# Field-interaction recommender: compressed pairwise interaction layers and a ReLU top tower

A Trainium2 kernel in raw Bass, and a series of changes to it. Each change is traced through the code, then its result is given.

The kernel scores 1024 rows as 32 "pairs" of 32 rows, in hand-synchronized instruction streams, one per engine. GpSimd gathers embedding rows; VectorE transposes them, splits them into three bf16 parts and forms field products in `prod`; TensorE spreads fields, contracts products with `w1s` and builds gram matrices; ScalarE moves PSUM results to SBUF; the sync queue makes shifted copies inside `left`. All grams and all later stages share the two banks of `ps_gram`, and `order` numbers every use of them through `use`. TensorE adds one to `bank_full` for each use and ScalarE one to `bank_read` for each evacuation, so use c takes bank c % 2 once use c - 2 has been read. After every eight pairs a tail runs the `kept`, `sum2`, `top1`, `top2` and `top3` stages for a quarter of the batch.

## The inputs

The reference program's inputs, by name, type and shape:

~~~text
dense_ctx: float32 [1024, 16]
ids: int32 [1024, 39]
tbl_0: float32 [1000, 32]
tbl_1: float32 [1250, 32]
tbl_2: float32 [1000, 32]
tbl_3: float32 [1250, 32]
tbl_4: float32 [1000, 32]
tbl_5: float32 [1250, 32]
tbl_6: float32 [12500, 32]
tbl_7: float32 [1000, 32]
tbl_8: float32 [12500, 32]
tbl_9: float32 [12500, 32]
tbl_10: float32 [12500, 32]
tbl_11: float32 [125000, 32]
tbl_12: float32 [1250, 32]
tbl_13: float32 [1000, 32]
tbl_14: float32 [12500, 32]
tbl_15: float32 [125000, 32]
tbl_16: float32 [1250, 32]
tbl_17: float32 [1250, 32]
tbl_18: float32 [125000, 32]
tbl_19: float32 [12500, 32]
tbl_20: float32 [125000, 32]
tbl_21: float32 [125000, 32]
tbl_22: float32 [12500, 32]
tbl_23: float32 [12500, 32]
tbl_24: float32 [1250, 32]
tbl_25: float32 [1000, 32]
tbl_26: float32 [125000, 32]
tbl_27: float32 [12500, 32]
tbl_28: float32 [12500, 32]
tbl_29: float32 [12500, 32]
tbl_30: float32 [1000, 32]
tbl_31: float32 [1250, 32]
tbl_32: float32 [1000, 32]
tbl_33: float32 [1000, 32]
tbl_34: float32 [12500, 32]
tbl_35: float32 [1250, 32]
tbl_36: float32 [12500, 32]
tbl_37: float32 [1250, 32]
tbl_38: float32 [12500, 32]
W_top1: float32 [208, 512]
b_top1: float32 [512]
W_top2: float32 [512, 256]
b_top2: float32 [256]
W_top3: float32 [256, 1]
L0_rec_W1: float32 [1521, 128]
L0_rec_W2: float32 [2496, 128]
~~~

## The kernel

This version passes the check below.

~~~python
from contextlib import ExitStack
import numpy as np
import concourse.bass as bass
from concourse import mybir
from concourse.alu_op_type import AluOpType as ALU
F32 = mybir.dt.float32
BF16 = mybir.dt.bfloat16
ACT = mybir.ActivationFunctionType
B, F, D = 1024, 39, 32
K1, K2 = 128, 128
H = K1 // 2
DENSE = 16
TOP1, TOP2 = 512, 256
P = 128
Q = P // D
RPAIR = 8
NPAIR = B // (Q * RPAIR)
A = P // (Q * RPAIR)
GATHERS = -(-F // A)
FPAD = GATHERS * A
ROW_SLOTS = 6
XH_SLOTS = 8
RBLK = RPAIR // 2
NB = RBLK * P
GROUPS = 3
GF = GROUPS * F
SHIFTS = [4, 3]
RIGHTS = len(SHIFTS)
LEFTS = max(SHIFTS)
CHUNKS = sum(SHIFTS)
SHIFT_ROWS = 120
QF = Q * F
GRAM = H + F
GRUN = [3, 3, 2]
QUARTERS = 4
QPAIRS = NPAIR // QUARTERS
NQ = B // QUARTERS
I2 = -(-F // 2)
LOW = D
LOW_STEPS = LOW // 4
HIGH_STEPS = -(-(F - LOW) // 2)
KEPT_STEPS = LOW_STEPS + HIGH_STEPS
GATHER_BOUND = 5
LEAD = 2
M1, M2 = TOP1 // P, TOP2 // P
def pair_fields(p, s):
    g, i = np.divmod(np.arange(GF), F)
    return (i + s) % F, (i + CHUNKS * g + sum(SHIFTS[:p + 1]) - 1) % F
def kept_places():
    low = [(LOW * (i % 4), i // 4, i) for i in range(LOW)]
    high = [(H * ((i - LOW) % 2), LOW_STEPS + (i - LOW) // 2, i) for i in range(LOW, F)]
    return low + high
def one_hot():
    out = np.zeros((3 * F, 1 + RIGHTS, P), np.float32)
    arrays = [np.arange(P) % F] + [pair_fields(p, 0)[1] for p in range(RIGHTS)]
    for n, field in enumerate(arrays):
        for part in range(3):
            out[part * F + field, n, np.arange(len(field))] = 1.0
    return out
def dlrm_tower(nc, ids, table, one_hot_sel, identity, w1_pairs, w1_mirrored, w1_kept, w1_kept_mirrored,
               w2, w_top1, b_top1,
               w_top2, b_top2, w_top3, dense_t, out):
    with ExitStack() as ctx:
        def sb(name, shape, dt=F32):
            return ctx.enter_context(nc.sbuf_tensor(name, shape, dt))
        def pb(name, shape):
            return ctx.enter_context(nc.psum_tensor(name, shape, F32))
        def sem(name):
            return ctx.enter_context(nc.semaphore(name))
        ids_raw = sb("ids_raw", [P, NPAIR + 1, GATHERS], mybir.dt.int32)
        idx = sb("idx", [P, NPAIR, GATHERS], mybir.dt.int32)
        rows = sb("rows", [P, ROW_SLOTS, GATHERS, D])
        xh = sb("xh", [P, XH_SLOTS, RPAIR, H + FPAD])
        rest = sb("rest", [P, RPAIR, F])
        parts = sb("parts", [P, 2, RPAIR, 3, F], BF16)
        xt = sb("xt", [3 * F, 2, 2, NB], BF16)
        left = sb("left", [P, 2, LEFTS, 2, NB])
        prod = sb("prod", [GF, CHUNKS, 2, NB])
        h1t = sb("h1t", [P, 2, NB])
        xdiag = sb("xdiag", [P, 2, RPAIR, Q, F])
        gh = sb("gh", [P, I2, QPAIRS, Q, RPAIR])
        gx = sb("gx", [P, KEPT_STEPS, QPAIRS, Q, RPAIR])
        sel = sb("sel", [3 * F, 1 + RIGHTS, P], BF16)
        ident = sb("ident", [P, P])
        ident_b = sb("ident_b", [P, P], BF16)
        w1s = sb("w1s", [GF, CHUNKS, H])
        w2s = sb("w2s", [P, I2, K2])
        w1k = sb("w1k", [P, KEPT_STEPS, K1 - H])
        w1k_a = sb("w1k_a", [P, KEPT_STEPS, K1 - H])
        w1k_b = sb("w1k_b", [P, KEPT_STEPS, K1 - H])
        wt1a = sb("wt1a", [K2, TOP1])
        wt1b = sb("wt1b", [H + DENSE, TOP1])
        wt2 = sb("wt2", [P, M1, TOP2])
        wt3 = sb("wt3", [P, M2])
        bt1 = sb("bt1", [P, M1])
        bt2 = sb("bt2", [P, M2])
        z2 = sb("z2", [K2, NQ])
        z1 = sb("z1", [H + DENSE, QUARTERS, NQ])
        t1 = sb("t1", [P, M1, NQ])
        t2 = sb("t2", [P, M2, NQ])
        y = sb("y", [1, NQ])
        stage = gh[:].rearrange("p i j q r -> p (i j q r)")
        sel_raw = stage[0:3 * F, 0:(1 + RIGHTS) * P].rearrange("p (n m) -> p n m", m=P)
        w1a = stage[0:GF, NB:NB + CHUNKS * H].rearrange("p (c k) -> p c k", k=H)
        w1b = stage[0:GF, 2 * NB:2 * NB + CHUNKS * H].rearrange("p (c k) -> p c k", k=H)
        ps_left = pb("ps_left", [P, 2, NB])
        ps_right = pb("ps_right", [P, 2, NB])
        ps_main = pb("ps_main", [P, NB])
        ps_turn = pb("ps_turn", [P, NB])
        ps_gram = pb("ps_gram", [P, 2, NB])
        ps_turn_b = ps_turn[:].bitcast(BF16)
        ids_in = sem("ids_in")
        consts_in = sem("consts_in")
        weights_in = sem("weights_in")
        idx_ready = sem("idx_ready")
        gathered = [sem(f"gathered{n}") for n in range(ROW_SLOTS)]
        out_done = sem("out_done")
        diag_zeroed = sem("diag_zeroed")
        sel_ready = sem("sel_ready")
        ident_ready = sem("ident_ready")
        w1_added = sem("w1_added")
        w1_ready = sem("w1_ready")
        gx_zeroed = sem("gx_zeroed")
        w1k_ready = sem("w1k_ready")
        x_turned = sem("x_turned")
        part1_ready = sem("part1_ready")
        rest_ready = sem("rest_ready")
        part2_ready = sem("part2_ready")
        part3_ready = sem("part3_ready")
        xt_in_psum = sem("xt_in_psum")
        xt_ready = sem("xt_ready")
        diag_ready = sem("diag_ready")
        left_in_psum = sem("left_in_psum")
        left_ready = sem("left_ready")
        shifted = [[sem(f"shifted{n}_{blk}") for blk in range(2)] for n in range(2)]
        right_in_psum = sem("right_in_psum")
        prod_ready = sem("prod_ready")
        prod_used = sem("prod_used")
        h1t_ready = sem("h1t_ready")
        h1_turned = sem("h1_turned")
        h1_ready = sem("h1_ready")
        bank_full = sem("bank_full")
        bank_read = sem("bank_read")
        block = ctx.enter_context(nc.Block())
        order = []
        for j in range(NPAIR + 1):
            here = [("gram", j, k) for k in range(len(GRUN))] if j < NPAIR else []
            if j and j % QPAIRS == 0:
                quarter = j // QPAIRS - 1
                here = ([("kept", quarter), ("sum2", quarter)] + [("top1", quarter, m) for m in range(M1)] + here[:1]
                        + [("top2", quarter, m) for m in range(M2)] + here[1:] + [("top3", quarter)])
            order += here
        use = {what: n for n, what in enumerate(order)}
        weights = [(w2s[:], w2), (w1k_a[:], w1_kept), (w1k_b[:], w1_kept_mirrored),
                   (wt1a[:], w_top1[H:H + K2]), (wt1b[0:H], w_top1[0:H]), (wt1b[H:H + DENSE], w_top1[H + K2:]),
                   (wt2[:], w_top2), (wt3[:], w_top3), (bt1[:], b_top1), (bt2[:], b_top2),
                   (z1[H:H + DENSE].rearrange("d a b -> d (a b)"), dense_t)]
        @block.sync
        def _(sp):
            sp.dma_start(ids_raw[:], ids).then_inc(ids_in, 16)
            for dst, src in ((ident[:], identity), (sel_raw, one_hot_sel), (w1a, w1_pairs), (w1b, w1_mirrored)):
                sp.dma_start(dst, src).then_inc(consts_in, 16)
            for j in range(NPAIR):
                if j >= 1:
                    for dst, src in weights[2 * j - 2:2 * j]:
                        sp.dma_start(dst, src).then_inc(weights_in, 16)
                sp.wait_ge(left_ready, j + 1)
                if j >= 2:
                    sp.wait_ge(prod_ready, 2 * RIGHTS * (j - 1))
                for blk in range(2):
                    for s in range(1, LEFTS):
                        sp.dma_start(left[0:SHIFT_ROWS, j % 2, s, blk], left[s:s + SHIFT_ROWS, j % 2, 0, blk])\
                          .then_inc(shifted[j % 2][blk], 16)
        @block.gpsimd
        def _(pool):
            pool.wait_ge(idx_ready, 1)
            for j in range(NPAIR):
                slot = j % ROW_SLOTS
                if j >= ROW_SLOTS:
                    pool.wait_ge(x_turned, j - ROW_SLOTS + 1)
                for g in range(GATHERS):
                    nc.gpsimd.indirect_dma_start(
                        rows[:, slot, g, :], None, table,
                        bass.IndirectOffsetOnAxis(ap=idx[:, j, g:g + 1], axis=0)).then_inc(gathered[slot], 16)
        @block.vector
        def _(dve):
            dve.wait_ge(ids_in, 16)
            nc.vector.tensor_tensor(idx[:], ids_raw[:, 0:NPAIR], ids_raw[:, NPAIR:].broadcast_to([P, NPAIR, GATHERS]),
                                    ALU.add).then_inc(idx_ready, 1)
            nc.vector.memset(xdiag[:], 0.0).then_inc(diag_zeroed, 1)
            nc.vector.memset(gx[D:H, LOW_STEPS:], 0.0).then_inc(gx_zeroed, 1)
            dve.wait_ge(consts_in, 64)
            nc.vector.tensor_tensor(w1s[:], w1a, w1b, ALU.add).then_inc(w1_added, 1)
            dve.wait_ge(w1_added, 1)
            nc.vector.tensor_copy(w1s[0:F, SHIFTS[0] - 1, :], w1a[0:F, SHIFTS[0] - 1, :]).then_inc(w1_ready, 1)
            def turn_pair(j):
                slot = j % ROW_SLOTS
                dve.wait_ge(gathered[slot], 16 * GATHERS * (j // ROW_SLOTS + 1))
                if j >= XH_SLOTS:
                    dve.wait_ge(bank_full, use["gram", j - XH_SLOTS, 2] + 1)
                nc.vector.transpose(xh[:, j % XH_SLOTS, :, H:].rearrange("p r (g a) -> p g r a", a=A),
                                    rows[:, slot].rearrange("p g (r a) -> p g r a", a=A)).then_inc(x_turned, 1)
            def split_pair(j):
                x = xh[:, j % XH_SLOTS, :, H:GRAM]
                if j >= 2:
                    dve.wait_ge(xt_in_psum, j - 1)
                dve.wait_ge(x_turned, j + 1)
                nc.vector.tensor_copy(parts[:, j % 2, :, 0, :], x).then_inc(part1_ready, 1)
                dve.wait_ge(part1_ready, j + 1)
                nc.vector.tensor_tensor(rest[:], x, parts[:, j % 2, :, 0, :], ALU.subtract).then_inc(rest_ready, 1)
                dve.wait_ge(rest_ready, j + 1)
                nc.vector.tensor_copy(parts[:, j % 2, :, 1, :], rest[:]).then_inc(part2_ready, 1)
                dve.wait_ge(part2_ready, j + 1)
                nc.vector.tensor_tensor(parts[:, j % 2, :, 2, :], rest[:], parts[:, j % 2, :, 1, :],
                                        ALU.subtract).then_inc(part3_ready, 1)
            def products(j, p, blk):
                n = (RIGHTS * j + p) * 2 + blk
                c = sum(SHIFTS[:p])
                ns = SHIFTS[p]
                if p == 0:
                    dve.wait_ge(left_ready, j + 1)
                    dve.wait_ge(shifted[j % 2][blk], 16 * (LEFTS - 1) * (j // 2 + 1))
                dve.wait_ge(right_in_psum, n + 1)
                if j >= 1:
                    dve.wait_ge(prod_used, RIGHTS * (j - 1) + p + 1)
                nc.vector.tensor_tensor(prod[:, c:c + ns, blk, :],
                                        ps_right[0:GF, n % 2, :].unsqueeze(1).broadcast_to([GF, ns, NB]),
                                        left[0:GF, j % 2, 0:ns, blk, :], ALU.mult).then_inc(prod_ready, 1)
            for j in range(-LEAD, NPAIR):
                if j + LEAD < GATHER_BOUND:
                    turn_pair(j + LEAD)
                    split_pair(j + LEAD)
                if j == QPAIRS - 1:
                    dve.wait_ge(weights_in, 16 * len(weights))
                    nc.vector.tensor_tensor(w1k[:], w1k_a[:], w1k_b[:], ALU.add).then_inc(w1k_ready, 1)
                for p in range(RIGHTS):
                    if p == 1 and GATHER_BOUND <= j + LEAD + 1 < NPAIR:
                        turn_pair(j + LEAD + 1)
                        split_pair(j + LEAD + 1)
                    if 0 <= j + 1 < NPAIR:
                        for blk in range(2):
                            products(j + 1, p, blk)
        @block.scalar
        def _(act):
            act.wait_ge(consts_in, 64)
            nc.scalar.copy(ident_b[:], ident[:]).then_inc(ident_ready, 1)
            nc.scalar.copy(sel[:], sel_raw).then_inc(sel_ready, 1)
            def move_xt(j):
                act.wait_ge(xt_in_psum, j + 1)
                nc.scalar.copy(xt[:, j % 2].rearrange("p a b -> p (a b)"),
                               ps_turn_b[0:3 * F, 0:2 * NB]).then_inc(xt_ready, 1)
            def make_diag(j):
                if j >= 2:
                    act.wait_ge(bank_full, use["gram", j - 2, 2] + 1)
                if j == 0:
                    act.wait_ge(diag_zeroed, 1)
                act.wait_ge(x_turned, j + 1)
                for q in range(Q):
                    at = slice(q * D, (q + 1) * D)
                    done = nc.scalar.copy(xdiag[at, j % 2, :, q, :],
                                          xh[at, j % XH_SLOTS, :, H:GRAM])
                done.then_inc(diag_ready, 1)
            def move_left(j):
                act.wait_ge(left_in_psum, j + 1)
                if j >= 2:
                    act.wait_ge(prod_ready, 2 * RIGHTS * (j - 1))
                    for blk in range(2):
                        act.wait_ge(shifted[j % 2][blk], 16 * (LEFTS - 1) * (j // 2))
                nc.scalar.copy(left[:, j % 2, 0], ps_left[:]).then_inc(left_ready, 1)
            def move_h1t(j):
                act.wait_ge(prod_used, RIGHTS * (j + 1))
                if j >= 2:
                    act.wait_ge(h1_turned, j - 1)
                nc.scalar.copy(h1t[:, j % 2, :], ps_main[:]).then_inc(h1t_ready, 1)
            def move_h1(j):
                act.wait_ge(h1_turned, j + 1)
                if j >= XH_SLOTS:
                    act.wait_ge(bank_full, use["gram", j - XH_SLOTS, 2] + 1)
                dst = xh[:, j % XH_SLOTS, :, 0:H].rearrange("p (b r) k -> p r b k", b=2)
                nc.scalar.copy(dst, ps_turn[:].rearrange("p (r b k) -> p r b k", r=RBLK, b=2)).then_inc(h1_ready, 1)
            def move_gram(j, k):
                c = use["gram", j, k]
                quarter = j // QPAIRS
                if quarter == 0:
                    act.wait_ge(w1_ready, 1)
                    act.wait_ge(gx_zeroed, 1)
                else:
                    act.wait_ge(bank_full, use["sum2", quarter - 1] + 1)
                act.wait_ge(bank_full, c + 1)
                r = slice(sum(GRUN[:k]), sum(GRUN[:k + 1]))
                src = ps_gram[:, c % 2, 0:GRUN[k] * QF].rearrange("j (r q i) -> j i q r", r=GRUN[k], q=Q)
                for odd in range(2):
                    n = len(range(odd, F, 2))
                    nc.scalar.copy(gh[odd * H:(odd + 1) * H, 0:n, j % QPAIRS, :, r], src[0:H, odd::2])
                for a in range(4):
                    nc.scalar.copy(gx[a * LOW:(a + 1) * LOW, 0:LOW_STEPS, j % QPAIRS, :, r], src[H:H + LOW, a:LOW:4])
                for odd in range(2):
                    n = len(range(LOW + odd, F, 2))
                    last = nc.scalar.copy(gx[odd * H:odd * H + F, LOW_STEPS:LOW_STEPS + n, j % QPAIRS, :, r],
                                          src[H:GRAM, LOW + odd::2])
                last.then_inc(bank_read, 1)
            def move_sums(quarter):
                c = use["kept", quarter]
                act.wait_ge(bank_full, c + 1)
                for half in range(2):
                    last = nc.scalar.copy(z1[0:K1 - H, quarter, half * P:(half + 1) * P],
                                          ps_gram[half * H:(half + 1) * H, c % 2, 0:P])
                last.then_inc(bank_read, 1)
                act.wait_ge(bank_full, c + 2)
                nc.scalar.copy(z2[:], ps_gram[:, (c + 1) % 2, 0:NQ]).then_inc(bank_read, 1)
            def move_top(stage, quarter, count, dst, bias):
                if quarter == 0:
                    act.wait_ge(weights_in, 16 * len(weights))
                for m in range(count):
                    c = use[stage, quarter, m]
                    act.wait_ge(bank_full, c + 1)
                    nc.scalar.activation(dst[:, m, :], ps_gram[:, c % 2, 0:NQ], ACT.Relu,
                                         bias=bias[:, m:m + 1]).then_inc(bank_read, 1)
            def give_y(quarter):
                c = use["top3", quarter]
                act.wait_ge(bank_full, c + 1)
                if quarter >= 1:
                    act.wait_ge(out_done, 16 * quarter)
                nc.scalar.copy(y[:], ps_gram[0:1, c % 2, 0:NQ]).then_inc(bank_read, 1)
                act.wait_ge(bank_read, c + 1)
                act.dma_start(out[quarter * NQ:(quarter + 1) * NQ, :].rearrange("b o -> o b"), y[:])\
                   .then_inc(out_done, 16)
            for j in range(-LEAD, NPAIR + 2):
                gram_now = 0 <= j - 1 < NPAIR
                tail_now = (j - 1) % QPAIRS == 0 and j - 1 > 0
                quarter = (j - 1) // QPAIRS - 1
                if gram_now:
                    move_h1(j - 1)
                if 0 <= j - 2 < NPAIR:
                    move_gram(j - 2, 2)
                if (j - 2) % QPAIRS == 0 and j - 2 > 0:
                    give_y((j - 2) // QPAIRS - 1)
                if 0 <= j < NPAIR:
                    make_diag(j)
                if j + LEAD < NPAIR:
                    move_xt(j + LEAD)
                if tail_now:
                    move_sums(quarter)
                    move_top("top1", quarter, M1, t1, bt1)
                if gram_now:
                    move_gram(j - 1, 0)
                if tail_now:
                    move_top("top2", quarter, M2, t2, bt2)
                if gram_now:
                    move_gram(j - 1, 1)
                if j + LEAD < NPAIR:
                    move_left(j + LEAD)
                if 0 <= j < NPAIR:
                    move_h1t(j)
            give_y(QUARTERS - 1)
            act.wait_ge(out_done, 16 * QUARTERS)
        @block.tensor
        def _(pe):
            def turn_x(j):
                pe.wait_ge(part3_ready, j + 1)
                if j >= 1:
                    pe.wait_ge(xt_ready, j)
                if j >= LEAD + 1:
                    pe.wait_ge(h1_ready, j - LEAD)
                for r in range(RPAIR):
                    last = nc.tensor.transpose(ps_turn_b[0:3 * F, r * P:(r + 1) * P],
                                               parts[:, j % 2, r].rearrange("p a f -> p (a f)"), ident_b[:])
                last.then_inc(xt_in_psum, 1)
            def spread_left(j):
                pe.wait_ge(xt_ready, j + 1)
                if j >= 1:
                    pe.wait_ge(left_ready, j)
                for blk in range(2):
                    last = nc.tensor.matmul(ps_left[:, blk, :], sel[:, 0, :], xt[:, j % 2, blk, :],
                                            start=True, stop=True)
                last.then_inc(left_in_psum, 1)
            def spread_right(j, p, blk):
                n = (RIGHTS * j + p) * 2 + blk
                if n >= 2:
                    pe.wait_ge(prod_ready, n - 1)
                nc.tensor.matmul(ps_right[:, n % 2, :], sel[:, 1 + p, :], xt[:, j % 2, blk, :],
                                 start=True, stop=True).then_inc(right_in_psum, 1)
            def contract(j, p):
                if j == 0:
                    pe.wait_ge(w1_ready, 1)
                if p == 0 and j >= 1:
                    pe.wait_ge(h1t_ready, j)
                pe.wait_ge(prod_ready, (RIGHTS * j + p) * 2 + 2)
                for c in range(sum(SHIFTS[:p]), sum(SHIFTS[:p + 1])):
                    for blk in range(2):
                        last = nc.tensor.matmul(ps_main[blk * H:(blk + 1) * H, :], w1s[:, c, :], prod[:, c, blk, :],
                                                start=(c == 0), stop=(c == CHUNKS - 1))
                last.then_inc(prod_used, 1)
            def turn_h1(j):
                pe.wait_ge(h1t_ready, j + 1)
                pe.wait_ge(xt_ready, min(j + LEAD + 1, NPAIR))
                if j >= 1:
                    pe.wait_ge(h1_ready, j)
                for r in range(RBLK):
                    last = nc.tensor.transpose(ps_turn[:, r * P:(r + 1) * P], h1t[:, j % 2, r * P:(r + 1) * P],
                                               ident[:])
                last.then_inc(h1_turned, 1)
            def grams(j, k):
                c = use["gram", j, k]
                if k == 0:
                    pe.wait_ge(h1_ready, j + 1)
                    pe.wait_ge(diag_ready, j + 1)
                if c >= 2:
                    pe.wait_ge(bank_read, c - 1)
                for n in range(GRUN[k]):
                    r = sum(GRUN[:k]) + n
                    last = nc.tensor.matmul(ps_gram[0:GRAM, c % 2, n * QF:(n + 1) * QF],
                                            xh[:, j % XH_SLOTS, r, 0:GRAM],
                                            xdiag[:, j % 2, r].rearrange("p q i -> p (q i)"),
                                            start=True, stop=True)
                last.then_inc(bank_full, 1)
            def sums(quarter):
                c = use["kept", quarter]
                if quarter == 0:
                    pe.wait_ge(weights_in, 16 * len(weights))
                    pe.wait_ge(w1k_ready, 1)
                pe.wait_ge(bank_read, c)
                for n in range(KEPT_STEPS):
                    of = slice(0, P if n < LOW_STEPS else F if n == KEPT_STEPS - 1 else H + F)
                    for half in range(2):
                        last = nc.tensor.matmul(ps_gram[half * H:(half + 1) * H, c % 2, 0:P], w1k[of, n, :],
                                                gx[of, n, half * QPAIRS // 2:(half + 1) * QPAIRS // 2]
                                                .rearrange("k j q r -> k (j q r)"),
                                                start=(n == 0), stop=(n == KEPT_STEPS - 1))
                last.then_inc(bank_full, 1)
                for n in range(I2):
                    of = slice(0, P if 2 * n + 1 < F else H)
                    last = nc.tensor.matmul(ps_gram[:, (c + 1) % 2, 0:NQ], w2s[of, n, :],
                                            gh[of, n].rearrange("k j q r -> k (j q r)"),
                                            start=(n == 0), stop=(n == I2 - 1))
                last.then_inc(bank_full, 1)
            def top(what, rows_out, operands):
                c = use[what]
                pe.wait_ge(bank_read, c - 1)
                for n, (w, x, made_by) in enumerate(operands):
                    if use[made_by] >= c - 1:
                        pe.wait_ge(bank_read, use[made_by] + 1)
                    last = nc.tensor.matmul(ps_gram[0:rows_out, c % 2, 0:NQ], w, x,
                                            start=(n == 0), stop=(n == len(operands) - 1))
                last.then_inc(bank_full, 1)
            def top1(quarter):
                for m in range(M1):
                    at = slice(m * P, (m + 1) * P)
                    top(("top1", quarter, m), P, [(wt1b[:, at], z1[:, quarter, :], ("kept", quarter)),
                                                  (wt1a[:, at], z2[:], ("sum2", quarter))])
            def top2(quarter):
                for m in range(M2):
                    top(("top2", quarter, m), P, [(wt2[:, k, m * P:(m + 1) * P], t1[:, k, :], ("top1", quarter, k))
                                                  for k in range(M1)])
            def top3(quarter):
                top(("top3", quarter), 1, [(wt3[:, k:k + 1], t2[:, k, :], ("top2", quarter, k)) for k in range(M2)])
            pe.wait_ge(ident_ready, 1)
            pe.wait_ge(sel_ready, 1)
            for j in range(-LEAD, NPAIR + 2):
                feed = 0 <= j + 1 < NPAIR
                main = 0 <= j < NPAIR
                gram_now = 0 <= j - 1 < NPAIR
                tail_now = (j - 1) % QPAIRS == 0 and j - 1 > 0
                quarter = (j - 1) // QPAIRS - 1
                if gram_now:
                    turn_h1(j - 1)
                if main:
                    contract(j, 0)
                if feed:
                    spread_right(j + 1, 0, 0)
                if j + LEAD < NPAIR:
                    turn_x(j + LEAD)
                if feed:
                    spread_right(j + 1, 0, 1)
                if tail_now:
                    sums(quarter)
                    top1(quarter)
                if gram_now:
                    grams(j - 1, 0)
                if tail_now:
                    top2(quarter)
                if gram_now:
                    grams(j - 1, 1)
                if j + LEAD < NPAIR:
                    spread_left(j + LEAD)
                if main:
                    contract(j, 1)
                if feed:
                    spread_right(j + 1, 1, 0)
                    spread_right(j + 1, 1, 1)
                if gram_now:
                    grams(j - 1, 2)
                if tail_now:
                    top3(quarter)
def kernel(**inputs):
    from concourse import bacc
    from concourse.bass_utils import run_bass_kernel_spmd
    nc = bacc.Bacc("TRN2", target_bir_lowering=False, num_devices=1)
    arrays = {}
    def give(name, a):
        a = np.ascontiguousarray(a)
        arrays[name] = a
        return nc.dram_tensor(name, a.shape, mybir.dt.from_np(a.dtype), kind="ExternalInput").ap()
    tables = [np.asarray(inputs[f"tbl_{f}"]) for f in range(F)]
    fields = np.minimum(np.arange(FPAD), F - 1)
    ids = np.asarray(inputs["ids"])[:, fields].reshape(NPAIR, Q, RPAIR, GATHERS, A)
    ids = ids.transpose(1, 2, 4, 0, 3).reshape(P, NPAIR, GATHERS)
    start = np.concatenate([[0], np.cumsum([len(t) for t in tables])]).astype(np.int32)[fields]
    start = np.tile(start.reshape(GATHERS, A).T, (Q * RPAIR, 1))
    ids = np.concatenate([ids, start[:, None]], axis=1)
    w1 = np.asarray(inputs["L0_rec_W1"]).reshape(F, F, K1)
    forward = np.zeros((GF, CHUNKS, H), w1.dtype)
    mirrored = np.zeros((GF, CHUNKS, H), w1.dtype)
    for p in range(RIGHTS):
        for s in range(SHIFTS[p]):
            i, j = pair_fields(p, s)
            c = sum(SHIFTS[:p]) + s
            forward[:, c], mirrored[:, c] = w1[i, j, 0:H], w1[j, i, 0:H]
    forward[(GROUPS - 1) * F:, sum(SHIFTS[:RIGHTS - 1])] = 0
    mirrored[(GROUPS - 1) * F:, sum(SHIFTS[:RIGHTS - 1])] = 0
    w2 = np.asarray(inputs["L0_rec_W2"]).reshape(F, H, K2)
    w2_rows = np.zeros((P, I2, K2), w2.dtype)
    for odd in range(2):
        n = len(range(odd, F, 2))
        w2_rows[odd * H:(odd + 1) * H, :n] = w2[odd::2].transpose(1, 0, 2)
    kept = np.zeros((2, P, KEPT_STEPS, K1 - H), w1.dtype)
    for at, n, i in kept_places():
        kept[0, at:at + i + 1, n] = w1[i, :i + 1, H:]
        kept[1, at:at + i, n] = w1[:i, i, H:]
    out = nc.dram_tensor("out", (B, 1), F32, kind="ExternalOutput").ap()
    dlrm_tower(
        nc, give("ids", ids), give("table", np.concatenate(tables)), give("one_hot", one_hot()), give("identity", np.eye(P, dtype=np.float32)),
        give("w1_pairs", forward), give("w1_mirrored", mirrored),
        give("w1_kept", kept[0]), give("w1_kept_mirrored", kept[1]), give("w2", w2_rows),
        give("w_top1", np.asarray(inputs["W_top1"])),
        give("b_top1", np.asarray(inputs["b_top1"]).reshape(M1, P).T),
        give("w_top2", np.asarray(inputs["W_top2"]).reshape(M1, P, TOP2).transpose(1, 0, 2)),
        give("b_top2", np.asarray(inputs["b_top2"]).reshape(M2, P).T),
        give("w_top3", np.asarray(inputs["W_top3"]).reshape(M2, P).T),
        give("dense_t", np.asarray(inputs["dense_ctx"]).T), out)
    return run_bass_kernel_spmd(nc, [arrays], core_ids=[0]).results[0]["out"]
~~~

## The check

Each version is built for the chip and then run in the instruction-level simulator with its race detector on. The run must end, and the outputs must be finite and agree with the reference within bounds. A version can fail by a data race (a PSUM bank conflict among them), a semaphore race, a deadlock, NaN or inf, wrong values, a read of memory that it has not written, or a refusal by the build. The simulator fills memory that was never written with NaN and refuses most reads of bytes that still belong to an earlier tile.

## Change 1, to the kernel above

~~~diff
--- before.py
+++ after.py
@@ -350,6 +350,8 @@
                     move_gram(j - 1, 1)
                 if j + LEAD < NPAIR:
                     move_left(j + LEAD)
+                if tail_now:
+                    move_top("top2", quarter, M2, t2, bt2)
                 if 0 <= j < NPAIR:
                     move_h1t(j)
             give_y(QUARTERS - 1)
@@ -474,7 +476,6 @@
                     spread_right(j + 1, 0, 1)
                 if tail_now:
                     sums(quarter)
-                    top1(quarter)
                 if gram_now:
                     grams(j - 1, 0)
                 if tail_now:
@@ -483,6 +484,8 @@
                     grams(j - 1, 1)
                 if j + LEAD < NPAIR:
                     spread_left(j + LEAD)
+                if tail_now:
+                    top2(quarter)
                 if main:
                     contract(j, 1)
                 if feed:
~~~

The tensor block loses its `top1(quarter)` call and gains a second `top2(quarter)` after `spread_left`, while the scalar block gains a second `move_top("top2", ...)` after `move_left`. Two things are to be checked: whether every `bank_full` count that `move_top` waits for is supplied by the matmuls `use` assigns to it, and whether `t1` holds the current quarter's `top1` results when `top2` reads it.

For the first tail, `order` numbers the grams of eight pairs 0 to 23, then `kept` 24, `sum2` 25, `top1` 26 to 29, `("gram", 8, 0)` 30 and `top2` 31 and 32. In iteration `j = 9`, `sums(quarter)` brings `bank_full` to 26. The tensor engine's next use of `ps_gram` is then `grams(j - 1, 0)` with c = 30, where `pe.wait_ge(bank_read, c - 1)` asks for 29. On the scalar engine `move_sums` brings `bank_read` to 26, and `move_top("top1", quarter, M1, t1, bt1)` follows with c = 26, so `act.wait_ge(bank_full, c + 1)` asks for 27.

The 27th `bank_full` must come from the gram that is held for `bank_read` 29. The 27th `bank_read` must come from the activation that is held for `bank_full` 27. Neither count can leave 26.

`t1` is filled by the `top1` activations, which now have no `top1` matmuls behind them, so its contents would be wrong too. Both `top2(quarter)` calls stand behind the held gram, so the deadlock is met first.

Verdict: it deadlocks.

Result: the version deadlocked.

~~~text
DeadlockException: Deadlock detected!
simulate(): machine quiescent with 44 timeline(s) still parked — deadlock:
  core 0 I-155: parked on SemWait { wait: SyncWait { sync_type: semaphore, id: 127, ant_name: Some("left_ready"), wait_mode: sem_ge_imm, wait_value: Some(12), wait_reg: None }, receive_overhead_ns: 0 }
  core 0 I-1636: parked on SemWait { wait: SyncWait { sync_type: semaphore, id: 132, ant_name: Some("right_in_psum"), wait_mode: sem_ge_imm, wait_value: Some(43), wait_reg: None }, receive_overhead_ns: 11 }
  core 0 I-2657: parked on SemWait { wait: SyncWait { sync_type: semaphore, id: 138, ant_name: Some("bank_full"), wait_mode: sem_ge_imm, wait_value: Some(27), wait_reg: None }, receive_overhead_ns: 8 }
[cut]
~~~

## Change 2, to the kernel above

~~~diff
--- before.py
+++ after.py
@@ -341,15 +341,16 @@
                     move_xt(j + LEAD)
                 if tail_now:
                     move_sums(quarter)
-                    move_top("top1", quarter, M1, t1, bt1)
                 if gram_now:
                     move_gram(j - 1, 0)
                 if tail_now:
-                    move_top("top2", quarter, M2, t2, bt2)
+                    move_top("top1", quarter, M1, t1, bt1)
                 if gram_now:
                     move_gram(j - 1, 1)
                 if j + LEAD < NPAIR:
                     move_left(j + LEAD)
+                if tail_now:
+                    move_top("top2", quarter, M2, t2, bt2)
                 if 0 <= j < NPAIR:
                     move_h1t(j)
             give_y(QUARTERS - 1)
@@ -474,11 +475,10 @@
                     spread_right(j + 1, 0, 1)
                 if tail_now:
                     sums(quarter)
-                    top1(quarter)
                 if gram_now:
                     grams(j - 1, 0)
                 if tail_now:
-                    top2(quarter)
+                    top1(quarter)
                 if gram_now:
                     grams(j - 1, 1)
                 if j + LEAD < NPAIR:
~~~

The scalar block moves its `top1` and `top2` evacuations one gram later each, and the tensor block calls `top1(quarter)` where `top2(quarter)` stood, with `order` unchanged. Two things are to be checked: whether each `move_top("top2", ...)` has matmuls on the tensor engine that fill its bank, and whether both engines walk `ps_gram` in the sequence that `use` numbers.

In the first tail `use` gives `top2` the numbers 31 and 32, so `move_top("top2", quarter, M2, t2, bt2)` waits for `bank_full` 32 and 33. The tensor block's tail now consists of `sums`, `top1` and `top3`, so those two evacuations have no matmuls of their own. That is a fault, but the scalar engine reaches it only after `move_left`, and an earlier wait already decides.

`order` still places `top1` at 26 to 29 and `("gram", 8, 0)` at 30. In iteration `j = 9` both engines finish uses 24 and 25, leaving `bank_full` and `bank_read` at 26, and both go straight to that gram. The tensor engine's `grams(j - 1, 0)` has c = 30 and waits for `bank_read` 29. The scalar engine's `move_gram(j - 1, 0)` waits for `bank_full` 31.

Uses 26 to 29, which would supply the missing counts, stand behind these waits on both queues. The gram waits for three evacuations queued behind its own evacuation, and that evacuation waits for the gram, so both engines stop.

Verdict: it deadlocks.

Result: the version deadlocked.

~~~text
DeadlockException: Deadlock detected!
simulate(): machine quiescent with 48 timeline(s) still parked — deadlock:
  core 0 I-155: parked on SemWait { wait: SyncWait { sync_type: semaphore, id: 127, ant_name: Some("left_ready"), wait_mode: sem_ge_imm, wait_value: Some(12), wait_reg: None }, receive_overhead_ns: 0 }
  core 0 I-1636: parked on SemWait { wait: SyncWait { sync_type: semaphore, id: 132, ant_name: Some("right_in_psum"), wait_mode: sem_ge_imm, wait_value: Some(43), wait_reg: None }, receive_overhead_ns: 11 }
  core 0 I-2657: parked on SemWait { wait: SyncWait { sync_type: semaphore, id: 138, ant_name: Some("bank_full"), wait_mode: sem_ge_imm, wait_value: Some(31), wait_reg: None }, receive_overhead_ns: 8 }
[cut]
~~~

## Change 3, to the kernel above

~~~diff
--- before.py
+++ after.py
@@ -160,17 +160,21 @@
             sp.dma_start(ids_raw[:], ids).then_inc(ids_in, 16)
             for dst, src in ((ident[:], identity), (sel_raw, one_hot_sel), (w1a, w1_pairs), (w1b, w1_mirrored)):
                 sp.dma_start(dst, src).then_inc(consts_in, 16)
-            for j in range(NPAIR):
+            def shift_left(made, parity):
+                sp.wait_ge(left_ready, made)
+                for blk in range(2):
+                    for s in range(1, LEFTS):
+                        sp.dma_start(left[0:SHIFT_ROWS, parity, s, blk], left[s:s + SHIFT_ROWS, parity, 0, blk])\
+                          .then_inc(shifted[parity][blk], 16)
+            for j in range(QPAIRS):
                 if j >= 1:
                     for dst, src in weights[2 * j - 2:2 * j]:
                         sp.dma_start(dst, src).then_inc(weights_in, 16)
-                sp.wait_ge(left_ready, j + 1)
-                if j >= 2:
-                    sp.wait_ge(prod_ready, 2 * RIGHTS * (j - 1))
-                for blk in range(2):
-                    for s in range(1, LEFTS):
-                        sp.dma_start(left[0:SHIFT_ROWS, j % 2, s, blk], left[s:s + SHIFT_ROWS, j % 2, 0, blk])\
-                          .then_inc(shifted[j % 2][blk], 16)
+                shift_left(j + 1, j % 2)
+            with sp.Fori(QPAIRS, NPAIR, 2) as j:
+                for parity in range(2):
+                    turned = sp.snap(j + (parity + 1))
+                    shift_left(turned, parity)
         @block.gpsimd
         def _(pool):
             pool.wait_ge(idx_ready, 1)
~~~

The sync block's loop is unrolled only for the first `QPAIRS` pairs, runs the rest in `sp.Fori` two at a time, and no longer waits on `prod_ready`. Two things are to be checked: whether `left_ready` alone orders each copy into `left` after the `products` reads of two pairs earlier, and whether `turned` and `parity` give every later pair its own count and slot.

`shift_left` writes `left[0:SHIFT_ROWS, parity, s, blk]` for s = 1 to 3, whose first 117 rows `products` read two pairs earlier. For pair j the copies wait for `left_ready` j + 1, a count given by `move_left(j)`. That scalar copy stands behind `act.wait_ge(prod_ready, 2 * RIGHTS * (j - 1))`, which is four products for each of pairs 0 to j - 2. The Trainium skill, "PSUM — Partial Sum Buffer", states that the VectorE and ScalarE queues are strict FIFO, so these counts name exactly those products and that copy. `move_left(j)` also waits for `shifted[j % 2][blk]` at 48 × (j // 2), so the slot's older copies have landed. The chain from reads to `move_left` to new copies is closed.

`sp.Fori(QPAIRS, NPAIR, 2)` gives j = 8, 10, up to 30. Parity 0 gets `turned` 9, 11, up to 31 with slot 0; parity 1 gets 10, 12, up to 32 with slot 1. Four unrolled and twelve looped pairs per parity bring each `shifted` semaphore to 16 × 48 = 768, which is what `products` asks at pairs 30 and 31. The eleven weight loads remain in iterations 1 to 6.

Verdict: it passes the check.

Result: the version passed the check.
